# A change to a kernel

A Trainium2 kernel in raw Bass. Each change is traced through the code before it is run; then its result is given, and at the end why.

## The kernel

This version passes the check below. Parts that the changes do not touch are left out, as marked.

~~~python
from contextlib import ExitStack
import concourse.bass as bass
from concourse import mybir
ALU = mybir.AluOpType
ACT = mybir.ActivationFunctionType
AX = mybir.AxisListType
F32 = mybir.dt.float32
BF16 = mybir.dt.bfloat16
U32 = mybir.dt.uint32
P = 128
PARTS = 3
# ... lines 12 to 20 stand in the diff
    tiles = S // P
    half = 512
    rounds = []
    for qh in range(S // half):
        for kt in range((qh + 1) * half // P):
            q0 = max(qh * half, kt * P)
            rounds.append((qh, kt, q0, (qh + 1) * half - q0))
    last = [(qt, qt * P // half) for qt in range(tiles)]
    whole = [(qt, c) for qt in reversed(range(tiles)) for c in range(qt * P // half)]
    last.sort(key=lambda x: x[0] * P % half)
    order, wide = [], whole + last[len(last) - (len(last) - len(whole)) // 2:]
    narrow = last[:len(last) - (len(last) - len(whole)) // 2]
    while wide or narrow:
        order += wide[:1] + narrow[:1]
        wide, narrow = wide[1:], narrow[1:]
    per = len(order)
    leads = [(1, h, *x) for h in range(LEAD, HG) for x in order]
    leads += [(2, h, *x) for h in range(LEAD) for x in order]
    leads.insert((HG - LEAD) * per + TURN_LAG, None)
# ... lines 40 to 42 left out
def spread(rounds, leads, AHEAD, HG):
# ... lines 44 to 52 left out
    out, at, done, spent = [], 0, 0, 0
    for c in cost:
        spent += c
        here = []
        while at < len(leads) and (done + need[at] / 2) * total <= spent * whole:
            here.append(at)
            done += need[at]
            at += 1
        out.append(here)
    out[-1] += list(range(at, len(leads)))
    return out
def build(nc, x, ln_w, ln_b, wq, wk, wv, wo, rw, rb, w1, b1, w2, b2, sw1, sb1, sw2, sb2, out, debug=None):
    B, S, D = x.shape
    H, _, HD = wq.shape
    HG = 4
    G = H // HG
    T = S // P
    NT = B * T
    N = B * S
    E, _, F = w1.shape
    FC = F // P
    CAP = max(1, N // E)
    VW = HD + 1
    VWIN = (HG - 1) * VW + 32
    VALL = (H - HG) * VW + VWIN
    STACK = TERMS * HD
    CH = 4
    NCH = NT // CH
    QSCALE = float(HD) ** -0.5
    assert D == P and H * HD == P and S % 512 == 0
    rounds, order, leads = attention_plan(S, HG)
    NR = len(rounds)
    AHEAD = 2
    after = spread(rounds, leads, AHEAD, HG)
    NL = len(leads)
    NU = NL - 1
    PER = len(order)
    PRO = [(0, h, *x) for h in range(HG) for x in order] + \
          [(1, h, *x) for h in range(LEAD) for x in order]
    PRO.insert(HG * PER + TURN_LAG, None)
    diag = [r for r, (qh, kt, q0, n) in enumerate(rounds) if kt * P == q0]
# ... lines 94 to 99 stand in the diff
        def sem(name):
            return ctx.enter_context(nc.semaphore(name))
        psum = ctx.enter_context(nc.psum_tensor("psum", [P, 8, 512], F32))
        ident = sb("ident", [P, P])
# ... lines 104 to 109 stand in the diff
            def _(pool):
                pool.memset(ident[:], 0.0).then_inc(s_const, 1)
                pool.wait_ge(s_const, 1)
                pool.affine_select(out=ident[:], in_=ident[:], compare_op=ALU.not_equal, fill=1.0, base=0,
                                   pattern=[[-1, P]], channel_multiplier=1).then_inc(s_const, 1)
# ... lines 115 to 122 stand in the diff
            ROW = 2 * D + 1
            rowbuf = sb("rowbuf", [P, B, T, ROW])
            xnT = sb("xnT", [D, B, S])
            logits = sb("logits", [P, E, B, T])
            slot = sb("slot", [P, NT], U32)
            sorted_rows = nc.dram_tensor("sorted_rows", [E * CAP + N, ROW], F32).ap()
            project(nc, late, sem, locals() | dict(L0))
            route(nc, late, sem, locals() | dict(L0))
            experts(nc, late, sem, locals() | dict(L0))
        if debug is not None:
            s_dbg = sem("s_dbg")
            with nc.Block() as block:
                @block.sync
                def _(sp):
                    sp.dma_start(debug.rearrange("(b t p) d -> p (b t) d", b=B, p=P), attn[:].rearrange("p b t d -> p (b t) d")).then_inc(s_dbg, 16)
                    sp.wait_ge(s_dbg, 16)
# ... lines 139 to 163 stand in the diff
        parts = sb("parts", [P, 2, 2, PARTS, W], BF16)
        vwin = sb("vwin", [P, 2, CH, VALL])
        s_x = [sem(f"s_x{b}") for b in range(B)]
        s_w = sem("s_w")
# ... lines 168 to 329 stand in the diff
    STEPS = B * G
    PRO_UNITS = len(PRO) - 1
    NC = NR * HG
    HQ = 512
    TURN = leads.index(None)
    whole = T // 2
    LATE = (HG - LEAD) * PER
# ... lines 337 to 344 left out
            return s_max, PRO_UNITS + b * G * NU - back
        gg, nn = divmod(e, NL)
        i = b * G + gg
        if nn == TURN:
            return s_mrow, i + 2
        return s_max, PRO_UNITS + i * NU + nn + (nn < TURN)
    mturn_at = [n for n, a in enumerate(after) if leads.index(None) in a][0]
# ... lines 352 to 362 stand in the diff
        negm = sb("negm", [P, 2, T, PARTS, HG], BF16)
        mrow = sb("mrow", [PARTS * HG, 2, S], BF16)
        osum = sb("osum", [P, 2, HQ])
        rden = sb("rden", [P, 2, HQ // P, HG])
# ... lines 367 to 376 stand in the diff
        s_pool = sem("s_pool")
        s_whole = sem("s_whole")
        s_negm = sem("s_negm")
        s_mturn = sem("s_mturn")
        s_mrow = sem("s_mrow")
        s_cols = sem("s_cols")
# ... lines 383 to 386 left out
        s_oturn = [sem("s_oturn0"), sem("s_oturn1")]
        s_rden = sem("s_rden")
        s_norm = [sem("s_norm0"), sem("s_norm1")]
        NLD = 2 * PARTS + 1
        def plus(b, g):
            return b + g // G, g % G
# ... lines 393 to 409 stand in the diff
                        sp.dma_start(QS[STACK + i:STACK + i + 1, g], mrow[i * HG:(i + 1) * HG, g % 2]).then_inc(s_ml[g], 16)
# ... lines 411 to 421 stand in the diff
                        step(b, g, G)
                for g in range(G):
# ... lines 424 to 436 stand in the diff
                    wait_apart(pool, s_whole, i + 1, s_passed_pool)
                    if not isinstance(i, int) or i >= 2:
                        wait_apart(pool, s_mturn, i - 1, s_passed_pool)
                    pool.tensor_scalar(n[:, :, 0], m, -1.0, None, ALU.mult).then_inc(s_pool, 1)
                    wait_apart(pool, s_pool, 4 * i + 1, s_passed_pool)
                    pool.tensor_tensor(l[:, 0], m, n[:, :, 0], ALU.add).then_inc(s_pool, 1)
                    wait_apart(pool, s_pool, 4 * i + 2, s_passed_pool)
                    pool.tensor_scalar(n[:, :, 1], l[:, 0], -1.0, None, ALU.mult).then_inc(s_pool, 1)
                    wait_apart(pool, s_pool, 4 * i + 3, s_passed_pool)
                    pool.tensor_tensor(l[:, 1], l[:, 0], n[:, :, 1], ALU.add).then_inc(s_pool, 1)
                    wait_apart(pool, s_pool, 4 * i + 4, s_passed_pool)
                    pool.tensor_scalar(n[:, :, 2], l[:, 1], -1.0, None, ALU.mult).then_inc(s_negm, 1)
                def step(b, g, left_groups):
                    i = b * G + g
                    masks = [r for r in range(AHEAD, NR)] + [NR + r for r in range(AHEAD)]
                    for n, r in enumerate(masks):
                        if r % NR in diag and (r < NR or left_groups > 1):
                            mask(i + r // NR, r % NR)
                        if n == 3 and left_groups > 1:
                            split_maxima(*plus(b, g + 1))
                def mask(i, r):
                    wait_apart(pool, s_exp, (i * NR + r + 1) * HG, s_passed_pool)
                    tri = probs[:, r % 4, :, 0:P]
                    pool.affine_select(out=tri, in_=tri, compare_op=ALU.is_ge, fill=0.0, base=0,
                                       pattern=[[0, HG], [1, P]], channel_multiplier=-1).then_inc(s_mask, 1)
# ... lines 462 to 465 left out
                with pool.Fori(0, B - 1) as b:
# ... lines 467 to 471 left out
            def _(pe):
                def lead(buf, b, g, h, qt, c, first, free):
                    if first:
                        pe.wait_ge(s_ld[g], 16 * NLD * (b + 1))
# ... lines 476 to 478 left out
                    pe.matmul(rows[buf][:, 0:w], QS[0:STACK, g, h, qt * P:(qt + 1) * P],
                              KS[0:STACK, g, h, c * 512:c * 512 + w], start=True, stop=True).then_inc(s_rows, 1)
                def turn_maxima(buf, b, g, free):
                    pe.wait_ge(*free)
                    pe.wait_ge(s_negm, G * b + g + 1)
                    dst = rows[buf].bitcast(BF16)
                    for t in range(T):
                        last = pe.transpose(dst[0:PARTS * HG, t * P:(t + 1) * P],
                                            negm[:, g % 2, t].rearrange("p i h -> p (i h)"), identb[:])
                    last.then_inc(s_mturn, 1)
                def col(b, g, r, h):
                    i = b * G + g
                    qh, kt, q0, n = rounds[r]
                    if r == 0 and h == 0:
                        pe.wait_ge(s_ml[g], 16 * PARTS * (b + 1))
                    c = r * HG + h
                    if not isinstance(i, int) or i * NC + c >= COLS:
                        pe.wait_ge(s_exp, i * NC + c - COLS + 1)
                    pe.matmul(cols[c % COLS][:, 0:n], KS[:, g, h, kt * P:(kt + 1) * P], QS[:, g, h, q0:q0 + n],
                              start=True, stop=True).then_inc(s_cols, 1)
                def values(b, g, r):
# ... lines 500 to 508 left out
                    for h in range(HG):
                        last = pe.matmul(outs[qh][32 * h:32 * h + 32, q0 - qh * HQ:HQ],
                                         VS[:, g, kt, h * VW:h * VW + 32], probs[:, r % 4, h, 0:n],
                                         start=(kt == 0), stop=(kt == last_kt), skip_group_check=True)
                    last.then_inc(s_pv, 1)
                def turn_out(b, g, qh):
                    pe.wait_ge(s_oevac[qh], b * G + g + 1)
                    for t in range(HQ // P):
                        last = pe.transpose(outs[qh][:, t * P:(t + 1) * P], osum[:, qh, t * P:(t + 1) * P], ident[:])
                    last.then_inc(s_oturn[qh], 1)
                def step(b, g, left_groups):
                    i = b * G + g
                    for k in range(NR):
                        values(b, g, k)
                        for h in range(HG):
# ... lines 524 to 526 left out
                            elif left_groups > 1:
                                col(*plus(b, g + 1), r - NR, h)
                            for n in after[k * HG + h]:
# ... lines 530 to 534 left out
                                if x is None:
                                    free = row_user(b, g, n) if left_groups > 2 else (s_max, PRO_UNITS + i * NU + LATE)
                                    turn_maxima(buf, *plus(b, g + 1), free)
# ... lines 538 to 543 left out
                pe.wait_ge(s_init, 4)
# ... lines 545 to 563 left out
            def _(act):
# ... lines 565 to 575 left out
                def evac(b, g, qh):
                    i = b * G + g
                    last = [r for r in range(NR) if rounds[r][0] == qh][-1]
                    act.wait_ge(s_pv, i * NR + last + 1)
                    act.activation(osum[:, qh], outs[qh], ACT.Copy).then_inc(s_oevac[qh], 1)
                def maxima(b, g, buf):
                    act.wait_ge(s_mturn, b * G + g + 1)
                    if g >= 2:
                        act.wait_ge(s_ml[g - 2], 16 * PARTS * (b + 1))
                    else:
                        act.wait_ge(s_ml[g + 2], 16 * PARTS * b)
                    act.activation(mrow[:, g % 2], rows[buf].bitcast(BF16)[0:PARTS * HG], ACT.Copy).then_inc(s_mrow, 1)
# ... lines 588 to 609 left out
            def _(dve):
                def maxima(buf, m, w, h, qt, c):
                    n = width(qt, c)
                    tile = rows[buf][:, 0:n]
                    if c * 512 + n == (qt + 1) * P:
                        wait_apart(dve, s_rows, m + 1, s_passed_dve)
                        dve.wait_ge(s_init, 4)
# ... lines 617 to 625 left out
                def norm(b, g, qh):
# ... lines 627 to 629 left out
                    dve.reciprocal(rden[:, qh], o[:, :, :, HD]).then_inc(s_rden, 1)
                    dve.wait_ge(s_rden, 2 * i + qh + 1)
                    nt = HQ // P
                    dst = attn[:, b, qh * nt:(qh + 1) * nt, g * HG * HD:(g + 1) * HG * HD].rearrange("p t (h e) -> p t h e", h=HG)
                    dve.tensor_tensor(dst, o[:, :, :, 0:HD], rden[:, qh].unsqueeze(3).broadcast_to([P, nt, HG, HD]),
                                      ALU.mult).then_inc(s_norm[qh], 1)
# ... lines 636 to 666 left out
def project(nc, octx, sem, L):
    (attn, tokens, ident, psum, rowbuf, xnT, logits, wo, rw, rb) = (
        L[n] for n in "attn tokens ident psum rowbuf xnT logits wo rw rb".split())
    B, S, D, G, T, CH, E, ROW = (L[n] for n in "B S D G T CH E ROW".split())
    W = CH * P
    with ExitStack() as ctx:
        def sb(name, shape, dt=F32):
            return ctx.enter_context(nc.sbuf_tensor(name, shape, dt))
# ... lines 675 to 679 left out
        stat = sb("stat2", [P, 2, CH, 6])
        mv = sb("mv2", [P, 2, CH, 2])
        rstd = sb("rstd2", [P, 2, CH])
        tmp = sb("tmp2", [P, 2, 4, CH])
        y = sb("xn", [P, 2, CH, D])
        yT = sb("xnTc", [D, 2, W])
        s_w = sem("s_w2")
        s_passed = sem("s_passed_project")
# ... lines 688 to 692 left out
        s_dve = sem("s_dve2")
        s_var = sem("s_var2")
        s_sqrt = sem("s_sqrt2")
        s_y = sem("s_y2")
        s_yt = sem("s_yt2")
        s_yT = sem("s_yT2")
# ... lines 699 to 701 left out
        with nc.Block() as block:
            @block.sync
            def _(sp):
                sp.dma_start(wo_s[:], wo).then_inc(s_w, 16)
                sp.dma_start(rwT[:], rw.rearrange("e d -> d e"), allow_slow_non_contiguous=True).then_inc(s_w, 16)
                sp.dma_start(rb_s[:], rb.partition_broadcast(P)).then_inc(s_w, 16)
            @block.gpsimd
            def _(pool):
                pool.iota(rowbuf[:, :, :, 2 * D:].bitcast(U32), pattern=[[S, B], [P, T], [1, 1]], base=0,
                          channel_multiplier=1)
                with pool.Fori(0, B) as b:
                    for u in range(2):
                        pool.wait_ge(s_y, 2 * b + u + 1)
                        pool.tensor_copy(rowbuf[:, b, u * CH:(u + 1) * CH, 0:D], y[:, u]).then_inc(s_row, 1)
            @block.vector
            def _(dve):
                dve.wait_ge(s_w, 48)
                per = 7
                with dve.Fori(0, B) as b:
                    count = 0
                    for u in range(2):
                        def fence():
                            dve.wait_ge(s_dve, b * 2 * per + count)
                        x1 = rowbuf[:, b, u * CH:(u + 1) * CH, D:2 * D]
                        dve.wait_ge(s_o, 2 * b + u + 1)
                        dve.tensor_tensor(x1, tokens[:, b, u * CH:(u + 1) * CH],
                                          psum[:, 2].rearrange("p (t d) -> p t d", t=CH), ALU.add).then_inc(s_x1, 1)
                        wait_apart(dve, s_x1, 2 * b + u + 1, s_passed)
                        for t in range(CH):
                            last = dve.bn_stats(stat[:, u, t], x1[:, t])
                        last.then_inc(s_dve, 1)
                        count += 1
                        wait_apart(dve, s_dve, b * 2 * per + count, s_passed)
                        for t in range(CH):
                            last = dve.bn_aggr(mv[:, u, t], stat[:, u, t:t + 1])
                        last.then_inc(s_dve, 1)
# ... lines 738 to 740 left out
                        dve.tensor_scalar(c[:, 0], mv[:, u, :, 1], EPS, None, ALU.add).then_inc(s_var, 1)
                        dve.wait_ge(s_sqrt, 2 * b + u + 1)
                        dve.reciprocal(c[:, 2], c[:, 1]).then_inc(s_dve, 1)
                        count += 1
                        fence()
                        dve.tensor_tensor(c[:, 3], c[:, 2], c[:, 2], ALU.mult).then_inc(s_dve, 1)
                        count += 1
                        fence()
                        dve.tensor_tensor(c[:, 1], c[:, 3], c[:, 0], ALU.mult).then_inc(s_dve, 1)
                        count += 1
                        fence()
                        dve.tensor_scalar(c[:, 3], c[:, 1], -0.5, 1.5, ALU.mult, ALU.add).then_inc(s_dve, 1)
# ... lines 753 to 759 left out
                        for t in range(CH):
                            last = dve.tensor_scalar(y[:, u, t], x1[:, t], mv[:, u, t, 0:1], rstd[:, u, t:t + 1],
# ... lines 762 to 769 left out
            def _(pe):
                pe.wait_ge(s_w, 48)
                with pe.Fori(0, B) as b:
                    for u in range(2):
                        pe.wait_ge(s_a, 2 * b + u + 1)
                        pe.wait_ge(s_aT, 2 * b + u - 1 if u else 2 * b)
                        for t in range(CH):
                            last = pe.transpose(psum[:, u, t * P:(t + 1) * P], a_in[:, u, t], ident[:])
# ... lines 778 to 780 left out
                        for t in range(CH):
                            last = pe.matmul(psum[:, 2, t * P:(t + 1) * P], aT[:, u, t * P:(t + 1) * P], wo_s[:], start=True, stop=True)
# ... lines 783 to 785 left out
                        for t in range(CH):
                            last = pe.transpose(psum[:, 4 + u, t * P:(t + 1) * P], y[:, u, t], ident[:])
# ... lines 788 to 790 left out
                        for t in range(CH):
                            last = pe.matmul(psum[:, 6, t * E:(t + 1) * E], yT[:, u, t * P:(t + 1) * P], rwT[:], start=True, stop=True)
# ... lines 793 to 808 left out
def route(nc, octx, sem, L):
    (psum, rowbuf, logits, slot, sorted_rows) = (L[n] for n in "psum rowbuf logits slot sorted_rows".split())
    N, NT, E, CAP, ROW, D = (L[n] for n in "N NT E CAP ROW D".split())
    with ExitStack() as ctx:
        def sb(name, shape, dt=F32):
            return ctx.enter_context(nc.sbuf_tensor(name, shape, dt))
        before = sb("before", [P, P], BF16)
        ones = sb("ones", [P, P], BF16)
        rank = sb("rank", [P, E, NT])
        base = sb("base", [P, E, NT])
# ... lines 819 to 823 left out
        gate, pick, weigh, pos1, pos2, incl, one, two, prod = bufs.values()
# ... lines 825 to 829 left out
        s_dve = sem("s_dve3")
# ... lines 831 to 835 left out
        with nc.Block() as block:
# ... lines 837 to 842 left out
            def _(pool):
                count = [0]
                def own(ins):
                    ins.then_inc(s_c, 1)
                    count[0] += 1
                    pool.wait_ge(s_c, count[0])
                own(pool.memset(before[:], 1.0))
                own(pool.affine_select(out=before[:], in_=before[:], compare_op=ALU.is_gt, fill=0.0, base=0,
                                       pattern=[[1, P]], channel_multiplier=-1))
# ... lines 852 to 882 left out
                def own(ins):
                    ins.then_inc(s_dve, 1)
                    count[0] += 1
                    dve.wait_ge(s_dve, count[0])
# ... lines 887 to 942 left out
def experts(nc, octx, sem, L):
    (psum, ident, rowbuf, xnT, sorted_rows, w1, b1, w2, b2, sw1, sb1, sw2, sb2, out) = (
        L[n] for n in "psum ident rowbuf xnT sorted_rows w1 b1 w2 b2 sw1 sb1 sw2 sb2 out".split())
    B, N, S, NT, E, CAP, ROW, D, F, FC, CH = (L[n] for n in "B N S NT E CAP ROW D F FC CH".split())
    W = CH * P
    assert CAP == W and S == 2 * W
    with ExitStack() as ctx:
        def sb(name, shape, dt=F32):
            return ctx.enter_context(nc.sbuf_tensor(name, shape, dt))
# ... lines 952 to 960 left out
        s_passed = sem("s_passed_experts")
# ... lines 962 to 1099 left out
    for i, (shape, dtype) in enumerate(_OUTS):
# ... lines 1101 to 1106 left out
~~~

## The check

Each version is built for the chip and then run in the instruction-level simulator with its race detector on. The run must end, and the outputs must be finite and agree with the reference within bounds. A version can fail by a data race, a semaphore race, a deadlock, NaN or inf, wrong values, a read of memory that it has not written, or a refusal by the build. The simulator fills memory that was never written with NaN and refuses most reads of bytes that still belong to an earlier tile.

## Change 1, to the kernel above

~~~diff
--- before.py
+++ after.py
@@ -12,9 +12,9 @@
 TERMS = PARTS * PARTS
 MASKED = -3.0e38
 EPS = 1e-5
+TWO_ONES = 0x3F803F80
 TURN_LAG = 8
-LEAD = 2
-OUTS = 8
+LEAD = 3
 ROWS = 3
 COLS = 3
 def attention_plan(S, HG):
@@ -94,6 +94,16 @@
     qd = nc.dram_tensor("q_parts", [B, PARTS, P, S], BF16).ap()
     kd = nc.dram_tensor("k_parts", [B, PARTS, P, S], BF16).ap()
     vd = nc.dram_tensor("v_windows", [B, G, P, T, VWIN], F32).ap()
+    def load_group(sp, b, g):
+        own = slice(g * HG * HD, (g + 1) * HG * HD)
+        for i in range(PARTS):
+            at = slice(i * PARTS * HD, (i + 1) * PARTS * HD)
+            q_i = qd[b, i, own, :].rearrange("(e h) t -> e (h t)", h=HG)
+            sp.dma_start(QS[at, g].rearrange("p h t -> p (h t)"),
+                         q_i.unsqueeze(0).broadcast_to([PARTS, HD, HG * S])).then_inc(s_ld[g], 16)
+            sp.dma_start(KS[at, g].rearrange("p h t -> p (h t)"),
+                         kd[b, :, own, :].rearrange("j (e h) t -> j e (h t)", h=HG)).then_inc(s_ld[g], 16)
+        sp.dma_start(VS[:, g], vd[b, g]).then_inc(s_ld[g], 16)
     with ExitStack() as ctx:
         def sb(name, shape, dt=F32):
             return ctx.enter_context(nc.sbuf_tensor(name, shape, dt))
@@ -104,6 +114,15 @@
         identb = sb("identb", [P, P], BF16)
         tokens = sb("tokens", [P, B, T, D])
         attn = sb("attn", [P, B, T, D])
+        grp = ExitStack()
+        def sbg(name, shape, dt=F32):
+            return grp.enter_context(nc.sbuf_tensor(name, shape, dt))
+        QS = sbg("QS", [P, G, HG, S], BF16)
+        KS = sbg("KS", [P, G, HG, S], BF16)
+        VS = sbg("VS", [P, G, T, VWIN])
+        causal = sbg("causal", [P, 512])
+        s_init = sem("s_init")
+        s_ld = [sem(f"s_load{g}") for g in range(G)]
         s_const = sem("s_const")
         with nc.Block() as block:
             @block.gpsimd
@@ -115,8 +134,9 @@
                 pool.wait_ge(s_const, 2)
                 pool.tensor_copy(identb[:], ident[:]).then_inc(s_const, 1)
         L0 = dict(locals())
-        prepare(nc, ctx, sem, locals())
-        attention(nc, ctx, sem, locals())
+        prepare(nc, sem, load_group, locals())
+        attention(nc, ctx, sem, load_group, locals())
+        grp.close()
         with ExitStack() as late:
             def sb(name, shape, dt=F32):
                 return late.enter_context(nc.sbuf_tensor(name, shape, dt))
@@ -139,25 +159,27 @@
 def wait_apart(eng, sem, value, passed):
     eng.wait_ge(sem, value)
     eng.sem_inc(passed, 1)
-def prepare(nc, octx, sem, L):
-    (x, ln_w, ln_b, wq, wk, wv, tokens, ident, psum, qd, kd, vd) = (
-        L[n] for n in "x ln_w ln_b wq wk wv tokens ident psum qd kd vd".split())
-    B, S, D, H, HD, HG, G, T, NT, CH, NCH, VW, VWIN, VALL, QSCALE = (
-        L[n] for n in "B S D H HD HG G T NT CH NCH VW VWIN VALL QSCALE".split())
+def prepare(nc, sem, load_group, L):
+    (x, ln_w, ln_b, wq, wk, wv, tokens, ident, psum, qd, kd, vd, QS, KS, causal, s_init) = (
+        L[n] for n in "x ln_w ln_b wq wk wv tokens ident psum qd kd vd QS KS causal s_init".split())
+    B, S, D, H, HD, HG, G, T, CH, VW, VWIN, VALL, QSCALE = (
+        L[n] for n in "B S D H HD HG G T CH VW VWIN VALL QSCALE".split())
     W = CH * P
+    STORES = 2 + G
+    CHAIN = 7
+    assert T == 2 * CH
     with ExitStack() as ctx:
         def sb(name, shape, dt=F32):
             return ctx.enter_context(nc.sbuf_tensor(name, shape, dt))
         wq_s, wk_s, wv_s = sb("wq_s", [D, P]), sb("wk_s", [D, P]), sb("wv_s", [D, P])
         wq_r, wk_r = sb("wq_r", [D, H, HD]), sb("wk_r", [D, H, HD])
         gain, shift = sb("gain", [D, 1]), sb("shift", [D, 1])
-        eps = sb("eps", [P, 1])
-        stat = sb("stat", [P, 2, 2, CH, 6])
-        mv = sb("mv", [P, 2, 2, CH, 2])
-        rstd = sb("rstd", [P, 2, 2, CH])
-        tmp = sb("tmp", [P, 2, 2, 4, CH])
-        z = sb("z", [P, 2, CH, D])
-        y = sb("y", [P, 2, CH, D])
+        stat = sb("stat", [P, 2, T, 6])
+        mv = sb("mv", [P, 2, T, 2])
+        rstd = sb("rstd", [P, 2, T])
+        tmp = sb("tmp", [P, 2, 4, T])
+        z = sb("z", [P, T, D])
+        y = sb("y", [P, T, D])
         yT = sb("yT", [D, 2, W])
         full = sb("full", [P, 2, 2, W])
         rest = sb("rest", [P, 2, 2, W])
@@ -168,162 +190,211 @@
         s_passed = sem("s_passed_prepare")
         s_wp = sem("s_wp")
         s_vinit = sem("s_vinit")
-        s_dve = sem("s_dve")
-        s_var = sem("s_var")
-        s_sqrt = sem("s_sqrt")
+        s_ln = sem("s_ln")
+        s_var, s_sqrt = sem("s_var"), sem("s_sqrt")
+        s_z, s_sum = sem("s_z"), sem("s_sum")
         s_y = sem("s_y")
         s_yt = sem("s_yt")
         s_yT = sem("s_yT")
-        s_q, s_k, s_v = sem("s_q"), sem("s_k"), sem("s_v")
-        s_p1 = sem("s_p1")
-        s_split = sem("s_split")
+        s_prod = [sem("s_q"), sem("s_k")]
+        s_v = sem("s_v")
+        s_part1 = [sem("s_q_part1"), sem("s_k_part1")]
+        s_rest = [sem("s_q_rest"), sem("s_k_rest")]
+        s_parts = [sem("s_q_parts"), sem("s_k_parts")]
         s_vw = sem("s_vw")
         s_st = [sem("s_store0"), sem("s_store1")]
         with nc.Block() as block:
             @block.sync
             def _(sp):
-                for b in range(B):
-                    sp.dma_start(tokens[:, b], x[b].rearrange("(t p) d -> p t d", p=P)).then_inc(s_x[b], 16)
-                    if b == 0:
-                        for h0, ws in ((0, wq_r), (0, wk_r)):
-                            pass
-                        sp.dma_start(wq_r[:], wq.rearrange("h d e -> d h e")).then_inc(s_w, 16)
-                        sp.dma_start(wk_r[:], wk.rearrange("h d e -> d h e")).then_inc(s_w, 16)
-                        sp.dma_start(wv_s[:].rearrange("d (h e) -> d h e", h=H), wv.rearrange("h d e -> d h e")).then_inc(s_w, 16)
-                        sp.dma_start(gain[:], ln_w.rearrange("(d o) -> d o", o=1)).then_inc(s_w, 16)
-                        sp.dma_start(shift[:], ln_b.rearrange("(d o) -> d o", o=1)).then_inc(s_w, 16)
-                with sp.Fori(0, B) as b:
-                    for u in range(2):
-                        sp.wait_ge(s_split, 4 * b + 2 * u + 2)
+                def store(b):
+                    for u in range(2):
                         for a, dst in ((0, qd), (1, kd)):
+                            sp.wait_ge(s_parts[a], 2 * b + u + 1)
                             sp.dma_start(dst[b, :, :, u * W:(u + 1) * W].rearrange("i p t -> p i t"),
                                          parts[:, u, a]).then_inc(s_st[u], 16)
                         sp.wait_ge(s_vw, 2 * b + u + 1)
                         for g in range(G):
                             sp.dma_start(vd[b, g, :, u * CH:(u + 1) * CH, :],
                                          vwin[:, u, :, g * HG * VW:g * HG * VW + VWIN]).then_inc(s_st[u], 16)
+                for b in range(B):
+                    sp.dma_start(tokens[:, b], x[b].rearrange("(t p) d -> p t d", p=P)).then_inc(s_x[b], 16)
+                store(0)
+                sp.wait_ge(s_init, 4)
                 for u in range(2):
-                    sp.wait_ge(s_st[u], 16 * (2 + G) * B)
+                    sp.wait_ge(s_st[u], 16 * STORES)
+                for g in range(3):
+                    load_group(sp, 0, g)
+                with sp.Fori(1, B) as b:
+                    store(b)
+                for u in range(2):
+                    sp.wait_ge(s_st[u], 16 * STORES * B)
             @block.gpsimd
             def _(pool):
                 pool.memset(vwin[:, :, :, H * VW:], 0.0).then_inc(s_vinit, 1)
                 for u in range(2):
                     pool.memset(vwin[:, u, :, 0:H * VW].rearrange("p t (h v) -> p t h v", v=VW)[:, :, :, HD:], 1.0).then_inc(s_vinit, 1)
-                pool.memset(eps[:], EPS).then_inc(s_vinit, 1)
+                pool.wait_ge(s_vinit, 3)
+                pool.memset(QS[64:P].rearrange("p g h t -> p (g h t)").bitcast(U32), 0).then_inc(s_init, 1)
+                pool.memset(KS[64:P].rearrange("p g h t -> p (g h t)").bitcast(U32), TWO_ONES).then_inc(s_init, 1)
+                pool.wait_ge(s_init, 2)
+                pool.memset(causal[:], 0.0).then_inc(s_init, 1)
+                pool.wait_ge(s_init, 3)
+                pool.affine_select(out=causal[:, 512 - P:], in_=causal[:, 512 - P:], compare_op=ALU.is_ge, fill=MASKED,
+                                   base=0, pattern=[[-1, P]], channel_multiplier=1).then_inc(s_init, 1)
+                def add(b):
+                    pool.wait_ge(s_z, b + 1)
+                    pool.tensor_tensor(tokens[:, b], tokens[:, b], z[:], ALU.add).then_inc(s_sum, 1)
+                def split_k(b, u):
+                    f, r, p = full[:, u, 1], rest[:, u, 1], parts[:, u, 1]
+                    pool.wait_ge(s_part1[1], 2 * b + u + 1)
+                    pool.tensor_tensor(p[:, 1], f, p[:, 0], ALU.subtract)
+                    pool.tensor_tensor(r, f, p[:, 0], ALU.subtract).then_inc(s_rest[1], 1)
+                    pool.wait_ge(s_rest[1], 2 * b + u + 1)
+                    pool.tensor_tensor(p[:, 2], r, p[:, 1], ALU.subtract).then_inc(s_parts[1], 1)
+                add(0)
+                with pool.Fori(0, B - 1) as b:
+                    split_k(b, 0)
+                    add(b + 1)
+                    split_k(b, 1)
+                for u in range(2):
+                    split_k(B - 1, u)
             @block.vector
             def _(dve):
-                chain = [0]
-                def own(ins):
-                    ins.then_inc(s_dve, 1)
+                def statistics(b, n):
+                    if n == 0 and isinstance(b, int):
+                        dve.wait_ge(s_x[b], 16)
+                    if n == 1:
+                        wait_apart(dve, s_z, b + 1, s_passed)
+                    at = CHAIN * (2 * b + n)
+                    for t in range(T):
+                        last = dve.bn_stats(stat[:, n, t], tokens[:, b, t] if n == 0 else z[:, t])
+                    last.then_inc(s_ln, 1)
+                    wait_apart(dve, s_ln, at + 1, s_passed)
+                    for t in range(T):
+                        last = dve.bn_aggr(mv[:, n, t], stat[:, n, t:t + 1])
+                    last.then_inc(s_ln, 1)
+                    dve.wait_ge(s_ln, at + 2)
+                    dve.tensor_scalar(tmp[:, n, 0], mv[:, n, :, 1], EPS, None, ALU.add).then_inc(s_var, 1)
+                def normalise(b, n):
+                    at = CHAIN * (2 * b + n)
+                    c = tmp[:, n]
+                    dve.wait_ge(s_sqrt, 2 * b + n + 1)
+                    dve.reciprocal(c[:, 2], c[:, 1]).then_inc(s_ln, 1)
+                    dve.wait_ge(s_ln, at + 3)
+                    dve.tensor_tensor(c[:, 3], c[:, 2], c[:, 2], ALU.mult).then_inc(s_ln, 1)
+                    dve.wait_ge(s_ln, at + 4)
+                    dve.tensor_tensor(c[:, 1], c[:, 3], c[:, 0], ALU.mult).then_inc(s_ln, 1)
+                    dve.wait_ge(s_ln, at + 5)
+                    dve.tensor_scalar(c[:, 3], c[:, 1], -0.5, 1.5, ALU.mult, ALU.add).then_inc(s_ln, 1)
+                    dve.wait_ge(s_ln, at + 6)
+                    dve.tensor_tensor(rstd[:, n], c[:, 3], c[:, 2], ALU.mult).then_inc(s_ln, 1)
+                    dve.wait_ge(s_ln, at + 7)
+                    if not isinstance(b, int) or b > 0:
+                        if n == 0:
+                            dve.wait_ge(s_sum, b)
+                        else:
+                            dve.wait_ge(s_yt, 2 * b)
+                    for t in range(T):
+                        src, dst = (tokens[:, b, t], z[:, t]) if n == 0 else (z[:, t], y[:, t])
+                        last = dve.tensor_scalar(dst, src, mv[:, n, t, 0:1], rstd[:, n, t:t + 1], ALU.subtract, ALU.mult)
+                    last.then_inc(s_y if n else s_z, 1)
+                def split_q(b, u):
+                    f, r, p = full[:, u, 0], rest[:, u, 0], parts[:, u, 0]
+                    c = 2 * (2 * b + u)
+                    dve.wait_ge(s_part1[0], 2 * b + u + 1)
+                    dve.tensor_tensor(r, f, p[:, 0], ALU.subtract).then_inc(s_rest[0], 1)
+                    dve.wait_ge(s_rest[0], c + 1)
+                    dve.tensor_copy(p[:, 1], r).then_inc(s_rest[0], 1)
+                    dve.wait_ge(s_rest[0], c + 2)
+                    dve.tensor_tensor(p[:, 2], r, p[:, 1], ALU.subtract).then_inc(s_parts[0], 1)
+                statistics(0, 0)
                 dve.wait_ge(s_w, 80)
-                for a, (src, dst) in enumerate(((wq_r, wq_s), (wk_r, wk_s))):
+                for src, dst in ((wq_r, wq_s), (wk_r, wk_s)):
                     dve.tensor_copy(dst[:].rearrange("d (g e h) -> d g e h", g=G, e=HD),
                                     src[:].rearrange("d (g h) e -> d g e h", g=G)).then_inc(s_wp, 1)
-                for b in range(B):
+                normalise(0, 0)
+                statistics(0, 1)
+                normalise(0, 1)
+                for b in range(1, B):
                     dve.wait_ge(s_x[b], 16)
-                with dve.Fori(0, B) as b:
-                    count = 0
-                    per = 2 * 9 + 2
-                    for u in range(2):
-                        for n in range(2):
-                            src = tokens[:, b, u * CH:(u + 1) * CH] if n == 0 else z[:, u]
-                            dst = z[:, u] if n == 0 else y[:, u]
-                            for t in range(CH):
-                                last = dve.bn_stats(stat[:, u, n, t], src[:, t])
-                            last.then_inc(s_dve, 1)
-                            count += 1
-                            wait_apart(dve, s_dve, b * 2 * per + count, s_passed)
-                            for t in range(CH):
-                                last = dve.bn_aggr(mv[:, u, n, t], stat[:, u, n, t:t + 1])
-                            last.then_inc(s_dve, 1)
-                            count += 1
-                            dve.wait_ge(s_dve, b * 2 * per + count)
-                            c = tmp[:, u, n]
-                            dve.tensor_scalar(c[:, 0], mv[:, u, n, :, 1], EPS, None, ALU.add).then_inc(s_var, 1)
-                            dve.wait_ge(s_sqrt, b * 4 + u * 2 + n + 1)
-                            dve.reciprocal(c[:, 2], c[:, 1]).then_inc(s_dve, 1)
-                            count += 1
-                            dve.wait_ge(s_dve, b * 2 * per + count)
-                            dve.tensor_tensor(c[:, 3], c[:, 2], c[:, 2], ALU.mult).then_inc(s_dve, 1)
-                            count += 1
-                            dve.wait_ge(s_dve, b * 2 * per + count)
-                            dve.tensor_tensor(c[:, 1], c[:, 3], c[:, 0], ALU.mult).then_inc(s_dve, 1)
-                            count += 1
-                            dve.wait_ge(s_dve, b * 2 * per + count)
-                            dve.tensor_scalar(c[:, 3], c[:, 1], -0.5, 1.5, ALU.mult, ALU.add).then_inc(s_dve, 1)
-                            count += 1
-                            dve.wait_ge(s_dve, b * 2 * per + count)
-                            dve.tensor_tensor(rstd[:, u, n], c[:, 3], c[:, 2], ALU.mult).then_inc(s_dve, 1)
-                            count += 1
-                            dve.wait_ge(s_dve, b * 2 * per + count)
-                            if n == 1:
-                                dve.wait_ge(s_yt, 2 * b + u - 1 if u else 2 * b)
-                            for t in range(CH):
-                                last = dve.tensor_scalar(dst[:, t], src[:, t], mv[:, u, n, t, 0:1], rstd[:, u, n, t:t + 1],
-                                                         ALU.subtract, ALU.mult)
-                            last.then_inc(s_dve if n == 0 else s_y, 1)
-                            if n == 0:
-                                count += 1
-                                dve.wait_ge(s_dve, b * 2 * per + count)
-                                dve.tensor_tensor(src, src, dst, ALU.add).then_inc(s_dve, 1)
-                                count += 1
-                        for a in range(2):
-                            dve.wait_ge(s_p1, 4 * b + 2 * u + a + 1)
-                            if a == 0:
-                                dve.wait_ge(s_st[u], 16 * (2 + G) * b)
-                            dve.tensor_tensor(rest[:, u, a], full[:, u, a], parts[:, u, a, 0], ALU.subtract).then_inc(s_dve, 1)
-                            count += 1
-                            dve.wait_ge(s_dve, b * 2 * per + count)
-                            dve.tensor_copy(parts[:, u, a, 1], rest[:, u, a]).then_inc(s_dve, 1)
-                            count += 1
-                            dve.wait_ge(s_dve, b * 2 * per + count)
-                            dve.tensor_tensor(parts[:, u, a, 2], rest[:, u, a], parts[:, u, a, 1], ALU.subtract).then_inc(s_split, 1)
-                    assert count == 2 * per - 1 or count == 2 * per, (count, per)
-                    while count < 2 * per:
-                        dve.sem_inc(s_dve, 1)
-                        count += 1
+                with dve.Fori(0, B - 1) as b:
+                    for n in range(2):
+                        statistics(b + 1, n)
+                        split_q(b, n)
+                        normalise(b + 1, n)
+                for u in range(2):
+                    split_q(B - 1, u)
             @block.tensor
             def _(pe):
+                def products(b):
+                    later = not isinstance(b, int)
+                    pe.wait_ge(s_y, b + 1)
+                    if later:
+                        pe.wait_ge(s_yT, 2 * b)
+                    for u in range(2):
+                        for t in range(CH):
+                            last = pe.transpose(psum[:, u, t * P:(t + 1) * P], y[:, u * CH + t], ident[:])
+                        last.then_inc(s_yt, 1)
+                    for u in range(2):
+                        pe.wait_ge(s_yT, 2 * b + u + 1)
+                        for a, w in enumerate((wq_s, wk_s)):
+                            if later:
+                                pe.wait_ge(s_part1[a], 2 * b + u - 1)
+                            pe.matmul(psum[:, 2 + 2 * u + a], w[:], yT[:, u], start=True, stop=True).then_inc(s_prod[a], 1)
+                        if later:
+                            pe.wait_ge(s_vw, 2 * b + u - 1)
+                        for t in range(CH):
+                            last = pe.matmul(psum[:, 6 + u, t * P:(t + 1) * P], yT[:, u, t * P:(t + 1) * P], wv_s[:],
+                                             start=True, stop=True)
+                        last.then_inc(s_v, 1)
                 pe.wait_ge(s_wp, 2)
-                with pe.Fori(0, B) as b:
-                    for u in range(2):
-                        pe.wait_ge(s_y, 2 * b + u + 1)
-                        pe.wait_ge(s_yT, 2 * b + u - 1 if u else 2 * b)
-                        for t in range(CH):
-                            last = pe.transpose(psum[:, u, t * P:(t + 1) * P], y[:, u, t], ident[:])
-                        last.then_inc(s_yt, 1)
-                        pe.wait_ge(s_yT, 2 * b + u + 1)
-                        pe.wait_ge(s_p1, 4 * b + 2 * u)
-                        pe.matmul(psum[:, 2], wq_s[:], yT[:, u], start=True, stop=True).then_inc(s_q, 1)
-                        pe.matmul(psum[:, 3], wk_s[:], yT[:, u], start=True, stop=True).then_inc(s_k, 1)
-                        pe.wait_ge(s_vw, 2 * b + u)
-                        for t in range(CH):
-                            last = pe.matmul(psum[:, 4, t * P:(t + 1) * P], yT[:, u, t * P:(t + 1) * P], wv_s[:], start=True, stop=True)
-                        last.then_inc(s_v, 1)
+                products(0)
+                with pe.Fori(1, B) as b:
+                    products(b)
             @block.scalar
             def _(act):
-                act.wait_ge(s_w, 80)
-                act.wait_ge(s_vinit, 4)
-                with act.Fori(0, B) as b:
-                    for u in range(2):
-                        for n in range(2):
-                            act.wait_ge(s_var, 4 * b + 2 * u + n + 1)
-                            act.activation(tmp[:, u, n, 1], tmp[:, u, n, 0], ACT.Sqrt).then_inc(s_sqrt, 1)
+                def root(b, n):
+                    act.wait_ge(s_var, 2 * b + n + 1)
+                    act.activation(tmp[:, n, 1], tmp[:, n, 0], ACT.Sqrt).then_inc(s_sqrt, 1)
+                def gains(b):
+                    for u in range(2):
                         act.wait_ge(s_yt, 2 * b + u + 1)
                         act.activation(yT[:, u], psum[:, u], ACT.Identity, bias=shift[:], scale=gain[:]).then_inc(s_yT, 1)
-                        for a, s in ((0, s_q), (1, s_k)):
-                            act.wait_ge(s, 2 * b + u + 1)
-                            if a == 0:
-                                act.wait_ge(s_st[u], 16 * (2 + G) * b)
-                                act.wait_ge(s_split, 4 * b + (2 * u - 2 if u else 0))
-                            scale = QSCALE if a == 0 else 1.0
-                            act.activation(full[:, u, a], psum[:, 2 + a], ACT.Copy, scale=scale)
-                            act.activation(parts[:, u, a, 0], psum[:, 2 + a], ACT.Copy, scale=scale).then_inc(s_p1, 1)
-                        act.wait_ge(s_v, 2 * b + u + 1)
-                        act.activation(vwin[:, u, :, 0:H * VW].rearrange("p t (h v) -> p t h v", v=VW)[:, :, :, 0:HD],
-                                       psum[:, 4].rearrange("p (t h e) -> p t h e", t=CH, h=H), ACT.Copy).then_inc(s_vw, 1)
-def attention(nc, octx, sem, L):
-    (identb, ident, psum, qd, kd, vd, attn) = (L[n] for n in "identb ident psum qd kd vd attn".split())
+                def copies(b, u):
+                    if not isinstance(b, int) or b > 0:
+                        act.wait_ge(s_st[u], 16 * STORES * b)
+                    for a in range(2):
+                        act.wait_ge(s_prod[a], 2 * b + u + 1)
+                        scale = QSCALE if a == 0 else 1.0
+                        act.activation(full[:, u, a], psum[:, 2 + 2 * u + a], ACT.Copy, scale=scale)
+                        act.activation(parts[:, u, a, 0], psum[:, 2 + 2 * u + a], ACT.Copy, scale=scale).then_inc(s_part1[a], 1)
+                    act.wait_ge(s_v, 2 * b + u + 1)
+                    act.activation(vwin[:, u, :, 0:H * VW].rearrange("p t (h v) -> p t h v", v=VW)[:, :, :, 0:HD],
+                                   psum[:, 6 + u].rearrange("p (t h e) -> p t h e", t=CH, h=H), ACT.Copy).then_inc(s_vw, 1)
+                act.dma_start(wq_r[:], wq.rearrange("h d e -> d h e")).then_inc(s_w, 16)
+                act.dma_start(wk_r[:], wk.rearrange("h d e -> d h e")).then_inc(s_w, 16)
+                act.dma_start(wv_s[:].rearrange("d (h e) -> d h e", h=H), wv.rearrange("h d e -> d h e")).then_inc(s_w, 16)
+                act.dma_start(gain[:], ln_w.rearrange("(d o) -> d o", o=1)).then_inc(s_w, 16)
+                act.dma_start(shift[:], ln_b.rearrange("(d o) -> d o", o=1)).then_inc(s_w, 16)
+                for n in range(2):
+                    root(0, n)
+                act.wait_ge(s_w, 80)
+                act.wait_ge(s_vinit, 3)
+                gains(0)
+                for u in range(2):
+                    root(1, u)
+                    copies(0, u)
+                with act.Fori(1, B - 1) as b:
+                    gains(b)
+                    for u in range(2):
+                        root(b + 1, u)
+                        copies(b, u)
+                gains(B - 1)
+                for u in range(2):
+                    copies(B - 1, u)
+def attention(nc, octx, sem, load, L):
+    (identb, ident, psum, QS, KS, VS, causal, attn, s_init, s_ld) = (
+        L[n] for n in "identb ident psum QS KS VS causal attn s_init s_ld".split())
     B, S, D, H, HD, HG, G, T, VW, VWIN, STACK = (L[n] for n in "B S D H HD HG G T VW VWIN STACK".split())
     rounds, leads, after, NR, NL, NU, AHEAD, PRO, diag, PER = (
         L[n] for n in "rounds leads after NR NL NU AHEAD PRO diag PER".split())
@@ -352,11 +423,7 @@
     with ExitStack() as ctx:
         def sb(name, shape, dt=F32):
             return ctx.enter_context(nc.sbuf_tensor(name, shape, dt))
-        QS = sb("QS", [P, G, HG, S], BF16)
-        KS = sb("KS", [P, G, HG, S], BF16)
-        VS = sb("VS", [P, G, T, VWIN])
         probs = sb("probs", [P, 4, HG, HQ])
-        causal = sb("causal", [P, 512])
         rowmax = sb("rowmax", [P, 2, T, HG])
         left = sb("left", [P, 2, 2, T, HG])
         firstmax = sb("firstmax", [P, 2, T // 2, HG])
@@ -367,10 +434,8 @@
         rows = [psum[:, i] for i in range(ROWS)]
         cols = [psum[:, ROWS + i] for i in range(COLS)]
         outs = [psum[:, 6], psum[:, 7]]
-        s_init = sem("s_init")
         s_passed_dve = sem("s_passed_dve")
         s_passed_pool = sem("s_passed_pool")
-        s_ld = [sem(f"s_load{g}") for g in range(G)]
         s_ml = [sem(f"s_mload{g}") for g in range(G)]
         s_rows = sem("s_rows")
         s_max = sem("s_max")
@@ -393,17 +458,6 @@
         with nc.Block() as block:
             @block.sync
             def _(sp):
-                sp.wait_ge(s_init, 4)
-                def load(b, g):
-                    own = slice(g * HG * HD, (g + 1) * HG * HD)
-                    for i in range(PARTS):
-                        at = slice(i * PARTS * HD, (i + 1) * PARTS * HD)
-                        q_i = qd[b, i, own, :].rearrange("(e h) t -> e (h t)", h=HG)
-                        sp.dma_start(QS[at, g].rearrange("p h t -> p (h t)"),
-                                     q_i.unsqueeze(0).broadcast_to([PARTS, HD, HG * S])).then_inc(s_ld[g], 16)
-                        sp.dma_start(KS[at, g].rearrange("p h t -> p (h t)"),
-                                     kd[b, :, own, :].rearrange("j (e h) t -> j e (h t)", h=HG)).then_inc(s_ld[g], 16)
-                    sp.dma_start(VS[:, g], vd[b, g]).then_inc(s_ld[g], 16)
                 def load_maxima(b, g):
                     sp.wait_ge(s_mrow, G * b + g + 1)
                     for i in range(PARTS):
@@ -411,11 +465,9 @@
                 def step(b, g, left_groups):
                     if left_groups > 3:
                         sp.wait_ge(s_pv, (b * G + g) * NR)
-                        load(*plus(b, g + 3))
+                        load(sp, *plus(b, g + 3))
                     if left_groups > 1:
                         load_maxima(*plus(b, g + 1))
-                for g in range(3):
-                    load(0, g)
                 load_maxima(0, 0)
                 with sp.Fori(0, B - 1) as b:
                     for g in range(G):
@@ -424,13 +476,6 @@
                     step(B - 1, g, G - g)
             @block.gpsimd
             def _(pool):
-                pool.memset(QS[64:P].rearrange("p g h t -> p (g h t)"), 0.0).then_inc(s_init, 1)
-                pool.memset(KS[64:P].rearrange("p g h t -> p (g h t)"), 1.0).then_inc(s_init, 1)
-                pool.wait_ge(s_init, 2)
-                pool.memset(causal[:], 0.0).then_inc(s_init, 1)
-                pool.wait_ge(s_init, 3)
-                pool.affine_select(out=causal[:, 512 - P:], in_=causal[:, 512 - P:], compare_op=ALU.is_ge, fill=MASKED,
-                                   base=0, pattern=[[-1, P]], channel_multiplier=1).then_inc(s_init, 1)
                 def split_maxima(b, g):
                     i, w = G * b + g, g % 2
                     m, l, n = rowmax[:, w], left[:, w], negm[:, w]
~~~

### Trace

1. Hunks in order.
 - Constants: `TWO_ONES` added, `OUTS` dropped, `LEAD` 2→3 (changes `leads`, `PRO`, `LATE`).
 - `load_group` moved into `build`, taking `sp`.
 - `QS`, `KS`, `VS`, `causal` allocated in `grp`; `s_init`, `s_ld` created before `prepare`; `grp.close()` after `attention`.
 - `prepare` rewritten: `stat/mv/rstd/tmp/z/y` sized by T; semaphores `s_ln, s_z, s_sum, s_prod, s_part1, s_rest, s_parts`; banks 0-7.
 - Weight loads moved to Activation, the token add and the k split to Pool; first three group loads issued inside `prepare`.
 - `attention`: allocations, memsets and first loads removed; `load(sp, ...)` called.

2. Names and lifetimes. `load_group` reads `QS`, `KS`, `VS`, `s_ld`, which are bound before its first call, and `locals()` supplies the list that each function unpacks. The inner stacks of `prepare` and `attention` close before `grp.close()`, so the release order is last in, first out. `octx` leaves `prepare`; its printed body uses only its own `ctx`. The name `OUTS` is in no printed line; `outs` is built from `psum[:, 6], psum[:, 7]`.

3. Space. `load_group` for 0..2 plus `g + 3`, with `CH=4`, `T == 2 * CH`, suggests G=4, HD=8, S=1024. The group buffers take about 32+32+7.4+2 KiB. The `prepare` buffers take about 48 KiB: full and rest 16, parts 12, z, y and yT 12, vwin 5.2, weights 2.5. That makes about 123 KiB besides tokens and attn at 4 KiB per batch each. The late phase already holds about 20 KiB per batch (tokens, attn, rowbuf, xnT), so B is at most about 10, and at B=8 `prepare` reaches about 188 KiB against 208. This closes, with B not printed.

4. Pool start. Three `s_vinit` increments, then a wait of 3; `eps` has no remaining printed reader, and Activation's wait drops 4→3 to match. `memset(...bitcast(U32), TWO_ONES)`: does 0x3F803F80 survive an fp32 immediate? Its set bits span bits 29 to 7, 23 bits, so it is exact, and each half is 0x3F80, bf16 1.0. `s_init` climbs 1,2,3,4 with a wait before each dependent write. `sp.wait_ge(s_init, 4)` precedes `load_group`, which rewrites partitions 64-71. Closed.

5. First loads. `store(0)` issues 2+G=6 DMAs per u on `s_st[u]`; SP then waits `16 * STORES`=96 on both before reading `qd[0]`, `kd[0]`, `vd[0]`. No store(1) has been issued then, so only the full total can meet the wait. The Trainium skill's DMA page says only the full count means landed; the full count is what is awaited. The loads may still fly when the block ends, but the PE lead waits `s_ld[g]` at `16 * NLD * (b + 1)` with NLD=7, matching 2*3+1. Later reads of `qd[b]` come after `wait_ge(s_st[u], 16 * STORES * B)`.

6. Weights. Five Activation DMAs give `s_w`=80. DVE waits 80 and then raises `s_wp` twice; PE waits `s_wp` 2, so `wv_s` is ordered through DVE. Activation waits 80 before `gains`. No gap.

7. DVE chain counts. Per (b,n), `s_ln` rises at bn_stats, bn_aggr, reciprocal, and four tensor ops ending at rstd: 7 = `CHAIN`. (0,0) uses 1..7, (0,1) 8..14, and (1,0) starts at 14. `split_q` between `statistics` and `normalise` raises only `s_rest[0]` (c+1, c+2, two per unit) and `s_parts[0]`. `s_var` and `s_sqrt` use 2b+n+1 on both sides. The static `s_x[0]` wait precedes bn_stats; the others are met before the loop. Closed.

8. `z`, `y`, `tokens`. normalise(1,0) rewrites z after `s_sum`≥1, that is after add(0) read z. add(b) waits `s_z` b+1, after DVE's reads of tokens[:, b]; later DVE reads go to b+1. normalise(1,1) rewrites y after `s_yt`≥2, both transposes of batch 0. Last trip b=B-2 waits `s_sum` B-1 and `s_yt` 2(B-1), both reached. add(B-1) runs inside the last Pool trip, so every batch is summed.

9. PSUM. Transposes use banks 0,1; q/k use 2,3 (u=0) and 4,5 (u=1); v uses 6,7. products(1), u=0 waits `s_part1[a]`≥1 and `s_vw`≥1; u=1 waits 2; these are exactly copies(0,u). Banks 0,1 are rewritten after `s_yT`≥2b. Could `gains(b)` overwrite yT under the v matmuls of b-1? It waits for `s_yt` of b, issued after them, and the tensor engine page states that matmuls complete in program order. No two engines meet in a bank.

10. Splits and stores. copies(b,u) waits `s_st[u]`≥96b before touching `full`, `parts`, `vwin`. Those stores waited both `s_parts`, hence both splits had finished with `full`. In `split_k`, p[:,1] is written by an instruction without an increment, and the next one increments `s_rest[1]`. Is p[:,1] landed when read? Each Q7 core takes instructions in order and serves the same 16 partitions in both of these (the GPSIMD page warns only of other cores' partitions), so the second's completion follows the first on that core. This closes in hardware; the detector's view of it is a small residue.

11. Cycle check. Activation: root(1,0) needs `s_var` 3, which DVE raises before split_q(0,0) waits for copies(0,0). root(1,1) needs statistics(1,1), after normalise(1,0), which needs `s_sqrt` 3 and add(0), both done. copies(0,1) frees split_q(0,1). Pool: split_k(0,0), then add(1) on `s_z` 2, which needs no split_k. copies(1,0) needs store(0), which needs split_k(0,1), following add(1). No cycle in a first or middle trip; the tail drops the next batch and waits on less.

12. `LEAD`=3. With T=8, `order` has 12 entries, so NL stays 4*12+1=49; PRO goes from 73 to 85 entries, and both are 1 mod 3 for the row buffers. The turn moves from lead 32 to lead 20. Pool runs `split_maxima` at n==3, after masks 2 and 3, and needs leads 0..11; the next mask is round 8. Lead 12 is about a quarter of the leads, well before round 8 by round widths. The cost lines and Activation's order are left out; `LATE`, `TURN` and `mturn_at` are derived from `leads`.

13. Earlier turn and double buffers. `negm` for i is rewritten after `s_mturn` i-1; `mrow` waits `s_ml` of two groups earlier; `rowmax` of group i+2 starts to be filled in step i, after turn i in step i-1. Maxima land in rows 72-83 of QS, while leads read 0:STACK=72. The (2,h) leads read slot g+2, loaded during step g-1, while step g reloads slot g-1. Nothing overlaps.

14. Weighing. No fault was followed to a failure. The riskiest access is the early `load_group` read of `qd/kd/vd` and write of QS/KS, closed by `sp.wait_ge(s_st[u], 16 * STORES)` and `sp.wait_ge(s_init, 4)`. Residual doubt lies in the unprinted attention order under the earlier turn and in the Pool pair of step 10. A pass is forecast.

Verdict before the run: it passes the check (chance of passing: 77 in 100).

### Result

The version passed the check.

## Why change 1 passed

A near version failed with a data race:

~~~text
RaceCondition: Serialization hazard (Pool instruction with Q7 core 4 writing SBUF partitions 64-79 then Pool instruction with Q7 core 0 writing SBUF partitions 64-79): the earlier instruction is Pool instruction #11 and engine Pool is only synchronized with Pool instructions through #8 when the current instruction issues; two Q7 cores both reading, or both writing, the same 16 SBUF partitions at the same time can corrupt data and hang the Pool engine (seen on trn2 hardware). Make the Pool engine wait for the earlier instruction's completion before it issues the current one.
Earlier instruction:
[cut]
~~~

From that version to this one:

~~~diff
--- before.py
+++ after.py
@@ -234,6 +234,8 @@
                 for u in range(2):
                     pool.memset(vwin[:, u, :, 0:H * VW].rearrange("p t (h v) -> p t h v", v=VW)[:, :, :, HD:], 1.0).then_inc(s_vinit, 1)
+                pool.wait_ge(s_vinit, 3)
                 pool.memset(QS[64:P].rearrange("p g h t -> p (g h t)").bitcast(U32), 0).then_inc(s_init, 1)
                 pool.memset(KS[64:P].rearrange("p g h t -> p (g h t)").bitcast(U32), TWO_ONES).then_inc(s_init, 1)
+                pool.wait_ge(s_init, 2)
                 pool.memset(causal[:], 0.0).then_inc(s_init, 1)
                 pool.wait_ge(s_init, 3)
~~~

The change puts the Pool memsets of `vwin` and those of `QS[64:P]` and `KS[64:P]`, which have different start partitions, into one `nc.Block()`. `vwin` starts at partition 0, so its core 4 writes 64-79. `QS[64:P]` and `KS[64:P]` start at 64, so core 0 writes 64-79. `causal` starts at 0 again, which brings back core 4.

The deciding rule comes from the message: two Q7 cores both writing the same 16 partitions must be kept apart by waiting for the earlier instruction's completion. The bytes need not overlap.

`pool.wait_ge(s_vinit, 3)` covers all three `vwin` memsets before `QS`. `pool.wait_ge(s_init, 2)` covers `QS` and `KS` before `causal`. `QS` to `KS` needs no wait for this, since both start at 64. The later Pool operands of this block start at 0.

The near version lacks both waits. Its message has core 4 first and core 0 second, with Pool synchronised only through #8 and the earlier instruction #11. That order fits a `vwin` memset followed by a memset at 64, likely the last `vwin` one and `QS`. The reverse pair at `causal` is not in the printed part; a version lacking only that wait is not run.

In the earlier kernel `pool.wait_ge(s_init, 2)` already stood, and the `vwin` and `QS` memsets were in separate `nc.Block()`s, the likely protection there.

On a chip. No chip run of this version is shown, and a pass in the simulator leaves that open.

The trace in hindsight. The forecast was right, but the trace never saw the risk the near version exposes. Step 4 noted the wait on `s_vinit` without asking what it guards, and tested those on `s_init` only as guards for a "dependent write"; `QS` does not depend on `vwin`, nor `causal` on `QS` or `KS`.

Step 11 is false in "copies(1,0) needs store(0), which needs split_k(0,1)": it waits on `s_st[0]`, fed only by the u=0 stores, which need `split_k(0,0)`.

Step 13 is false in "rows 72-83": `QS[STACK + i:STACK + i + 1, g]` for three i gives rows 72-74 at HD=8.

Step 12 is false in one detail: `LATE` is `(HG - LEAD) * PER`, so it comes from `LEAD` and the length of `order`, not from `leads`.

Steps 3 and 12 rest on inferred shapes or left-out lines. For the check, the result settles the doubts about space, the Pool pair of step 10 and the earlier turn.

To carry over. When Pool memsets with different start partitions are brought into one stream, check that Pool waits for the earlier one's completion wherever different Q7 cores write the same 16 partitions, even in unrelated tensors.
